# Widening the first top-k threshold search from two to three bits per round, with the candidate counts split between the Vector and Scalar engines

A Trainium2 kernel in raw Bass, reviewed for correctness before it was run.

## The reference

~~~python
import numpy as np
import jax
import jax.numpy as jnp
def _softmax(x, axis=-1):
    return jax.nn.softmax(x, axis=axis)
def _gelu(x):
    return jax.nn.gelu(x, approximate=True)
def _silu(x):
    return jax.nn.silu(x)
def _sigmoid(x):
    return jax.nn.sigmoid(x)
def _layernorm(x, axis=-1, eps=1e-05):
    m = jnp.mean(x, axis=axis, keepdims=True)
    v = jnp.var(x, axis=axis, keepdims=True)
    return (x - m) / jnp.sqrt(v + eps)
def _scatter_add(tgt, idx, src, axis=0):
    return tgt.at[idx].add(src)
def _segment_sum(src, seg, n):
    return jax.ops.segment_sum(src, seg, n)
kernel_name = 'mk_seq_postln_d1_jaxref_r4_0fdc2e'
def setup_inputs(seed: int=0):
    np.random.seed(seed)
    _w = jnp.asarray
    def _L0_attn_setup():
        import jax, jax.numpy as jnp
        import numpy as np
        LN_EPS = 1e-05
        def _phi(x):
            return jax.nn.elu(x) + 1.0
        key = jax.random.key(seed)
        ks = jax.random.split(key, 5)
        B, N, D = (4, 2048, 256)
        s = 1.0 / np.sqrt(D)
        return {'H': jax.random.normal(ks[0], (B, N, D), dtype=jnp.float32), 'W_qkv': jax.random.normal(ks[1], (3 * D, D), dtype=jnp.float32) * s, 'b_qkv': jax.random.normal(ks[2], (3 * D,), dtype=jnp.float32) * 0.01, 'W_proj': jax.random.normal(ks[3], (D, D), dtype=jnp.float32) * s, 'b_proj': jax.random.normal(ks[4], (D,), dtype=jnp.float32) * 0.01, 'gamma': jnp.ones((D,), dtype=jnp.float32), 'beta': jnp.zeros((D,), dtype=jnp.float32)}
    _L0_attn_in = _L0_attn_setup()
    def _L0_ffn_setup():
        import jax, jax.numpy as jnp
        import numpy as np
        B, S, H = (4, 512, 256)
        E = 8
        GS = 2
        NG = E // GS
        F = int(H * 4 * (2.0 / 3.0))
        key = jax.random.key(seed)
        ks = jax.random.split(key, 7)
        sc_h = 1.0 / np.sqrt(H)
        sc_f = 1.0 / np.sqrt(F)
        return {'x': jax.random.normal(ks[0], (B, S, H), dtype=jnp.float32), 'Wr': jax.random.normal(ks[1], (H, E), dtype=jnp.float32) * sc_h, 'br': jnp.zeros((E,), dtype=jnp.float32), 'W_up': jax.random.normal(ks[2], (NG, H, F), dtype=jnp.float32) * sc_h, 'b_up': jax.random.normal(ks[3], (NG, F), dtype=jnp.float32) * 0.01, 'W_down': jax.random.normal(ks[4], (E, F, H), dtype=jnp.float32) * sc_f, 'b_down': jax.random.normal(ks[5], (E, H), dtype=jnp.float32) * 0.01}
    _L0_ffn_in = _L0_ffn_setup()
    _d = {'L0_attn_H': _L0_attn_in['H'], 'L0_attn_W_qkv': _L0_attn_in['W_qkv'], 'L0_attn_b_qkv': _L0_attn_in['b_qkv'], 'L0_attn_W_proj': _L0_attn_in['W_proj'], 'L0_attn_b_proj': _L0_attn_in['b_proj'], 'L0_attn_gamma': _L0_attn_in['gamma'], 'L0_attn_beta': _L0_attn_in['beta'], 'L0_ffn_Wr': _L0_ffn_in['Wr'], 'L0_ffn_br': _L0_ffn_in['br'], 'L0_ffn_W_up': _L0_ffn_in['W_up'], 'L0_ffn_b_up': _L0_ffn_in['b_up'], 'L0_ffn_W_down': _L0_ffn_in['W_down'], 'L0_ffn_b_down': _L0_ffn_in['b_down']}
    _x0 = _d['L0_attn_H']
    _d['L0_attn_H'] = jax.random.normal(jax.random.fold_in(jax.random.key(seed), 1), (1, 4096, 256), dtype=_x0.dtype)
    del _x0
    return _d
def reference(L0_attn_H, L0_attn_W_qkv, L0_attn_b_qkv, L0_attn_W_proj, L0_attn_b_proj, L0_attn_gamma, L0_attn_beta, L0_ffn_Wr, L0_ffn_br, L0_ffn_W_up, L0_ffn_b_up, L0_ffn_W_down, L0_ffn_b_down):
    def _L0_attn_ref(H, W_qkv, b_qkv, W_proj, b_proj, gamma, beta):
        import jax, jax.numpy as jnp
        import numpy as np
        LN_EPS = 1e-05
        def _phi(x):
            return jax.nn.elu(x) + 1.0
        B, N, D = H.shape
        num_heads = 16
        head_dim = D // num_heads
        residual = H
        qkv = jnp.einsum('bnd,ed->bne', H, W_qkv) + b_qkv
        qkv = qkv.reshape(B, N, 3, num_heads, head_dim).transpose(2, 0, 3, 1, 4)
        q, k, v = (qkv[0], qkv[1], qkv[2])
        q = _phi(q)
        k = _phi(k)
        kv = jnp.einsum('bhnd,bhnv->bhdv', k, v)
        k1 = k.sum(axis=2)
        qkv_out = jnp.einsum('bhnd,bhdv->bhnv', q, kv)
        qk1 = jnp.sum(q * k1[:, :, None, :], axis=-1, keepdims=True)
        out = qkv_out / jnp.clip(qk1, 1e-06, None)
        out = out.reshape(B, N, D)
        out = jnp.einsum('bnd,ed->bne', out, W_proj) + b_proj
        mu = out.mean(axis=-1, keepdims=True)
        var = out.var(axis=-1, keepdims=True)
        out = (out - mu) * jax.lax.rsqrt(var + LN_EPS) * gamma + beta
        return out + residual
    def _L0_ffn_ref(x, Wr, br, W_up, b_up, W_down, b_down):
        import jax, jax.numpy as jnp
        import numpy as np
        B, S, H = (4, 512, 256)
        E = 8
        GS = 2
        NG = E // GS
        F = int(H * 4 * (2.0 / 3.0))
        b, s, h = x.shape
        n_tok = b * s
        k = n_tok // E
        xf = x.reshape(n_tok, h)
        logits = xf @ Wr + br
        Sm = jax.nn.softmax(logits, axis=-1)
        G_t, idx_t = jax.lax.top_k(Sm.T, k)
        G = G_t.T
        idx = idx_t.T
        tokens = xf[idx]
        group = jnp.arange(E) // GS
        Wu = W_up[group]
        bu = b_up[group]
        mid = jax.nn.silu(jnp.einsum('keh,ehf->kef', tokens, Wu) + bu)
        out = jnp.einsum('kef,efh->keh', mid, W_down) + b_down
        y = jnp.zeros_like(xf).at[idx].add(G[..., None] * out)
        return y.reshape(b, s, h)
    x = L0_attn_H
    x = _layernorm(x + _L0_attn_ref(x, L0_attn_W_qkv, L0_attn_b_qkv, L0_attn_W_proj, L0_attn_b_proj, L0_attn_gamma, L0_attn_beta), axis=-1)
    x = _layernorm(x + _L0_ffn_ref(x, L0_ffn_Wr, L0_ffn_br, L0_ffn_W_up, L0_ffn_b_up, L0_ffn_W_down, L0_ffn_b_down), axis=-1)
    return x
_drawn_inputs = setup_inputs
def setup_inputs(seed=0):
    import zlib
    import numpy as np
    out = dict(_drawn_inputs(seed))
    spreads = {'L0_attn_gamma': (1.0, 0.2), 'L0_attn_beta': (0.0, 0.1), 'L0_ffn_br': (0.0, 0.1)}
    factors = {'L0_ffn_b_up': 25.214, 'L0_ffn_b_down': 8.0}
    for name, (base, spread) in spreads.items():
        noise = np.random.default_rng([zlib.crc32(name.encode()), seed]).standard_normal(out[name].shape)
        drawn = base * np.exp(spread * noise) if base else spread * noise
        out[name] = jnp.asarray(drawn.astype(out[name].dtype))
    for name, factor in factors.items():
        out[name] = (out[name] * factor).astype(out[name].dtype)
    return out
~~~

## The kernel before

This version passed the check below.

Parts that the change does not touch are left out, as marked.

~~~python
from contextlib import ExitStack
import numpy as np
import concourse.bass as bass
from concourse import mybir
P = 128
ALU = mybir.AluOpType
ACT = mybir.ActivationFunctionType
AX = mybir.AxisListType
F32 = mybir.dt.float32
BF16 = mybir.dt.bfloat16
I32 = mybir.dt.int32
N = 4096
D = 256
C = D // P
HEADS = 16
HD = D // HEADS
HH = HEADS // C
TB = 4
BLK = TB * P
NT = N // P
NB = NT // TB
HALVES = BLK // 2
E = 8
GS = 2
G = E // GS
F = int(D * 4 * (2.0 / 3.0))
FT = -(-F // P)
FR = F - (FT - 1) * P
KSEL = N // E
KT = KSEL // P
EPS = 1e-5
ROW = D + E
HC = D + 2
EH = E // 2
STARTS = 6
CH = 2 * P
BITS = 30
RB = 2
ROUNDS = BITS // RB
LATE = E - GS
NORMS = NT + GS * KT
CROWS = 8
CAND = (1 << RB) - 1
HIGH = (BITS - 16) // RB
LANES = CAND + 2
FIRSTS = 4
ABOVE = float(1 << 17)
RB2 = 3
ROUNDS2 = BITS // RB2
CAND2 = (1 << RB2) - 1
S_SIGN, S_LIMIT, S_ROUND = 0, LANES, LANES + CAND
S_STEP2 = S_ROUND + 2 * LANES * (ROUNDS + 2)
S_ALL = S_STEP2 + ROUNDS2 * CAND2
C_ID, C_HEAD, C_SAME, C_BEFORE, C_IOTA = (P * i for i in range(5))
C_HEAD8 = 5 * P
C_FOUR = C_HEAD8 + HH
C_TILE = C_FOUR + KT
C_PART = C_TILE + NT
C_HALF = C_PART + 1
C_EPS = C_HALF + 2 * TB
C_NEG = C_EPS + 2 * TB
C_PICK = C_NEG + 2 * TB
C_ALL = C_PICK + P
R_BK, R_BP, R_GAMMA, R_BETA = (D * i for i in range(4))
R_BR = 4 * D
W_ALL = 3 * D + E
W_V = 2 * D + E
R_ALL = R_BR + E
PER = N // 2 // P
PARTS = 3
HALF = PER // TB
def constants():
    p = np.arange(P)
    c = np.zeros((P, C_ALL), np.float32)
    c[:, C_ID:C_ID + P] = np.eye(P)
    c[:, C_HEAD:C_HEAD + P] = p[:, None] // HD == p // HD
    tile = p // EH
    order = tile % PER * 2 + tile // PER
    c[:, C_SAME:C_SAME + P] = p[:, None] % EH == p % EH
    c[:, C_BEFORE:C_BEFORE + P] = (p[:, None] % EH == p % EH) & (order[:, None] < order)
    c[:, C_IOTA:C_IOTA + P] = p
    c[:, C_HEAD8:C_HEAD8 + HH] = p[:, None] // HD == np.arange(HH)
    c[:, C_FOUR:C_FOUR + KT] = np.arange(KT)
    c[:, C_TILE:C_TILE + NT] = np.arange(NT)
    c[:, C_PART] = p
    c[:, C_HALF:C_HALF + 2 * TB] = -0.5
    c[:, C_EPS:C_EPS + 2 * TB] = EPS
    c[:, C_NEG:C_NEG + 2 * TB] = -1.0
    c[:, C_PICK:C_PICK + P] = ((p % 32 == 0) & (p // 32 < PARTS))[:, None]
    sign = [1.0] * (CAND + 1) + [-1.0]
    steps = sign + [KSEL - 0.5] * (CAND - 1) + [2.0 * KSEL - N - 1.0]
    for base, bits in ((0, BITS - 16), (1, 16)):
        for r in range(bits // RB + 1):
            step = 1 << (bits - RB * (r + 1)) if r < bits // RB else 0
            start = base if r == 0 else 0
            steps += [step * g for g in sign]
            steps += [start + step * q for q in range(CAND + 1)] + [0.5 - start - step * CAND]
    second = [j << (BITS - RB2 * (r + 1)) for r in range(ROUNDS2) for j in range(1, CAND2 + 1)]
    line = np.concatenate([np.array(steps, np.float32), np.array(second, np.int32).view(np.float32)])
    return c, np.tile(line, (P, 1))
def build(nc, x, xt, xtq, wqkv, bq, bv, wp, wpn, cols, rows, wr, wup, bup, wdn, cst, steps, out):
    with ExitStack() as ctx:
        def sb(name, shape, dt=F32):
            return ctx.enter_context(nc.sbuf_tensor(name, shape, dt))
        def sem(name):
            return ctx.enter_context(nc.semaphore(name))
        table = nc.dram_tensor("table", [N, ROW], F32, kind="Internal").ap()
        ysum = nc.dram_tensor("ysum", [N, D], F32, kind="Internal").ap()
        ps = ctx.enter_context(nc.psum_tensor("ps", [P, 8, 512], F32))
        cs = sb("cs", [P, C_ALL])
        stp = sb("stp", [P, S_ALL])
        rw = sb("rw", [P, R_ALL])
        wqkv_s = sb("wqkv_s", [P, C, W_ALL])
        wp_s = sb("wp_s", [P, C, D + E])
        wpn_s = sb("wpn_s", [P, C, D])
        col_s = sb("col_s", [P, 3, C])
        wp_sum = sb("wp_sum", [P, C])
        wp_mean = sb("wp_mean", [P, C])
        bp_sum = sb("bp_sum", [P, 1])
        bp_mean = sb("bp_mean", [P, 1])
        bp_col = sb("bp_col", [P, C])
        ones = sb("ones", [P, P])
        cw = sb("cw", [P, C, 4, E])
        kr = sb("kr", [P, 4, E])
        wr_s = sb("wr_s", [P, C, E])
        bq_s = sb("bq_s", [P, C])
        bv_s = sb("bv_s", [1, D])
        bup_s = sb("bup_s", [P, G, FT])
        h_all = sb("h_all", [P, NT, HC])
        ht_all = sb("ht_all", [P, C, N])
        heads = sb("heads", [P, NT, D])
        early = heads[:].rearrange("p t d -> p (t d)")
        ht_ring = early[:, 0:2 * C * BLK].rearrange("p (a c n) -> p a c n", a=2, c=C)
        kx, kneg, kexp = (early[:, at * D:(at + 4) * D].rearrange("p (a d) -> p a d", a=2) for at in (8, 12, 16))
        key = early[:, 20 * D:28 * D].rearrange("p (a u d) -> p a u d", a=4, u=2)
        kh = sb("kh", [P, C, HC])
        kht = sb("kht", [P, C, D])
        k1row = sb("k1row", [1, D])
        kvk = sb("kvk", [P, C, P + HH])
# ... lines 140 to 166 left out
        search = qrel[:].rearrange("p c n -> p (c n)").rearrange("p (a n) -> p a n", n=P)
        high_i, low_i = (search[:, a, :].bitcast(I32) for a in range(2))
        high, low, over, low_key, signs = (search[:, a, :] for a in range(2, 7))
        junk = qexp[:].rearrange("p c n -> p (c n)").rearrange("p (a n) -> p a n", n=P)
        cand = sb("cand", [P, LANES])
        ahead = sb("ahead", [P, LANES])
        kept = sb("kept", [P, CAND])
        level = sb("level", [P, 1])
        cnt = sb("cnt", [P, CAND], BF16)
        sv2 = sb("sv2", [P, P])
        cand2 = sb("cand2", [P, CAND2], I32)
# ... lines 178 to 198 left out
        dead = ht_all[:].rearrange("p c n -> p (c n)")
        mid = dead[:, 0:FT * KSEL].rearrange("p (f k) -> p f k", f=FT)
        hot = dead[:, FT * KSEL:FT * KSEL + NT * P // 2].bitcast(BF16).rearrange("p (k s) -> p k s", s=NT)
        iotas = sb("iotas", [P, P, NT], BF16)
        spare = sb("spare", [P, 1])
# ... lines 204 to 210 left out
        xg = sb("xg", [P, 2, KT, ROW])
        xgt = sb("xgt", [P, C, KSEL])
        yb = sb("yb", [P, KT, D])
        y_late = early[:, 0:KT * D].rearrange("p (j d) -> p j d", j=KT)
# ... lines 215 to 277 left out
        s_svmm = sem("s_svmm")
        s_high = sem("s_high")
        s_low = sem("s_low")
        s_key_low = sem("s_key_low")
# ... lines 282 to 339 left out
        block = ctx.enter_context(nc.Block())
        def pair_steps(eng, step):
            for j in range(4):
                step(0, j, "first")
# ... lines 344 to 348 left out
            for j in range(2):
                step(NB // 2, j, "drain")
        def tile_steps(step):
            for n in range(NB + HALF + 2):
                for t in range(TB):
# ... lines 354 to 398 left out
        def _(sp):
# ... lines 400 to 411 left out
            sp.dma_start(cs[:], cst).then_inc(s_wts, 16)
            sp.dma_start(stp[:], steps).then_inc(s_wts, 16)
            for at in (0, W_V):
                sp.dma_start(wqkv_s[:, :, at:at + D],
# ... lines 416 to 485 left out
        def _(pe):
# ... lines 487 to 558 left out
            def turn_tile(row):
                pe.wait_ge(s_turned, row)
                pe.wait_ge(s_att, (PER if row < PER else NT) + 2)
                for c in range(C):
                    mm = pe.transpose(ps[:, 4 + 3 * (row % 2), c * P:(c + 1) * P], heads[:, row, c * P:(c + 1) * P], ident)
# ... lines 564 to 605 left out
            for r in range(ROUNDS):
                pe.wait_ge(s_cnt, r + 1)
                pe.wait_ge(s_sign, r + 1)
                pe.matmul(ps[:, 1, 0:CAND], same[:], cnt[:], start=True, stop=True).then_inc(s_tot, 1)
            def totals_of(h):
                pe.wait_ge(s_sel, h + 1)
# ... lines 612 to 614 left out
            def places_of(h):
                pe.wait_ge(s_pick, 11 * h + 11)
                pe.transpose(ps[:, 7 if h else 0, CH:CH + P], place[:], ident).then_inc(s_pickmm, 1)
            def count_second(r):
                pe.wait_ge(s_cnt2, r + 1)
# ... lines 620 to 642 left out
            def expert(e):
# ... lines 644 to 667 left out
                for j in range(KT):
                    bank = down_bank(e, j)
                    if last:
                        pe.wait_ge(s_y, LATE * KT + (j + 3))
                    elif e < LATE or j < 2:
                        pe.wait_ge(s_y, e * KT + (j + 1))
                    else:
                        pe.wait_ge(s_xt, C * E)
                    for f in range(FT):
                        rows_ = P if f < FT - 1 else FR + 1
                        if j == 0:
                            pe.wait_ge(s_mid, e * FT + (f + 3))
# ... lines 680 to 700 left out
        def _(dve):
            dve.memset(h_all[:, :, D:HC], 1.0).then_inc(s_ones, 1)
            dve.sem_inc(s_kx, 2)
            def center():
# ... lines 705 to 707 left out
                dve.wait_ge(s_center, 1)
                dve.tensor_scalar(bp_mean[:], bp_sum[:], 1.0 / D, None, ALU.mult).then_inc(s_center, 1)
                dve.wait_ge(s_center, 2)
                dve.tensor_scalar(rw[:, R_BP:R_BP + D], rw[:, R_BP:R_BP + D], bp_mean[:, 0:1], None, ALU.subtract).then_inc(s_center, 1)
                dve.wait_ge(s_center, 3)
                dve.tensor_copy(bp_parts[:, 0:D], rw[0:PARTS * 32, R_BP:R_BP + D]).then_inc(s_parts, 1)
# ... lines 714 to 725 left out
            def keys(i, j, kind):
                if has(kind, j, 0):
                    dve.wait_ge(s_kmm, 4 * i + (j + 1))
                    if kind != "first" or j >= 2:
                        dve.wait_ge(s_key, 4 * i + (j - 1))
                    dve.tensor_scalar(xw[:, bass.ds(8 * i + 2 * j, 2), :], ps[:, 4 * (j % 2):4 * (j % 2) + 2, D:D + E], 2.0, None,
                                      ALU.mult).then_inc(s_xw, 1)
                    dve.tensor_tensor(kx[:, j % 2, :].rearrange("p (u d) -> p u d", u=2),
# ... lines 734 to 742 left out
                if kind == "first" and j == 3:
                    split()
                if kind in ("loop", "last"):
                    double(4 * i + (j - 4))
            def double(pair):
# ... lines 748 to 768 left out
            for c in range(C):
                dve.tensor_scalar(kvk[:, c, P:P + HH], cs[:, C_HEAD8:C_HEAD8 + HH], kh[:, c, D:D + 1], None, ALU.mult)
            make_q(0, 0)
            make_q(0, 1)
# ... lines 773 to 775 left out
            def prepare():
# ... lines 777 to 780 left out
                dve.wait_ge(s_center, 4)
                dve.tensor_scalar(wp_mean[:], wp_sum[:], 1.0 / D, None, ALU.mult).then_inc(s_center, 1)
                dve.wait_ge(s_center, 5)
                dve.wait_ge(s_kr, 1)
                for c in range(C):
                    dve.tensor_scalar(wp_s[:, c, 0:D], wp_s[:, c, 0:D], wp_mean[:, c:c + 1], None, ALU.subtract)
                    dve.scalar_tensor_tensor(out=wp_s[:, c, D:D + E], in0=kr[:, 0, :], scalar=wp_mean[:, c:c + 1],
                                             in1=ps[:, 7, (4 + c) * E:(5 + c) * E], op0=ALU.mult, op1=ALU.subtract).then_inc(s_folded, 1)
# ... lines 789 to 791 left out
            def tokens(n, t):
# ... lines 793 to 805 left out
                if attends(n):
                    dve.wait_ge(s_amm, TB * n + (t + 1))
                    bank = ps[:, 2 + t % 2, 0:C * (P + HH)].rearrange("p (c w) -> p c w", c=C)
                    dve.tensor_scalar(den[:, t].rearrange("p (c h) -> p c h", c=C), bank[:, :, P:P + HH], 1e-6, None,
                                      ALU.max).then_inc(s_den, 1)
                    dve.wait_ge(s_den, 2 * TB * n + (2 * t + 1))
                    dve.reciprocal(rden[:, t, :], den[:, t, :]).then_inc(s_den, 1)
                if has_row(n, t, 3):
                    stand(dve, s_st2, tile - 2)
                    dve.bn_aggr(mv[:, tile, 1, :], st[:]).then_inc(s_mv2, 1)
                if attends(n):
                    w = n // HALF
                    j = TB * (n - HALF * w) + t
                    dve.wait_ge(s_den, 2 * TB * n + (2 * t + 2))
                    dve.tensor_tensor(heads[:, PER * w:PER * (w + 1), :].rearrange("p (c h) (j d) -> p c h j d", c=C, j=PER)[:, :, :, j, :],
                                      bank[:, :, 0:P].rearrange("p c (h d) -> p c h d", h=HH),
                                      rden[:, t, :].rearrange("p (c h) -> p c h", c=C).unsqueeze(3).to_broadcast([P, C, HH, HD]),
                                      ALU.mult).then_inc(s_att, 1)
                if n == 0 and t == 1:
                    prepare()
                if prefetches(n) and t >= TB // 2:
                    make_q(n + 1, t - TB // 2)
                if has_row(n, t, 1):
                    u = (t - 1) % TB
                    dve.wait_ge(s_sq, tile)
                    dve.tensor_tensor(zg[:, u, :], ps[:, 5 + u % 2, 0:D], rw[:, R_GAMMA:R_GAMMA + D], ALU.mult).then_inc(s_zg, 1)
            dve.sem_inc(s_att, 2)
            dve.sem_inc(s_zg, 2)
            tile_steps(tokens)
            logit_rows(dve, CROWS, NT)
            wide = [P, NT, E]
            dve.wait_ge(s_lg, 2)
            dve.tensor_reduce(mx[:], lg[:], AX.X, ALU.max).then_inc(s_soft, 1)
            dve.wait_ge(s_soft, 1)
            dve.tensor_tensor(shifted[:], lg[:], mx[:].unsqueeze(2).to_broadcast(wide), ALU.subtract).then_inc(s_soft, 1)
            dve.memset(mid[0:64, FT - 1, :], 1.0).then_inc(s_midone, 1)
            dve.wait_ge(s_exp, 1)
            dve.tensor_reduce(sm[:], lg[:], AX.X, ALU.add).then_inc(s_soft, 1)
            dve.wait_ge(s_soft, 3)
            dve.reciprocal(mx[:], sm[:]).then_inc(s_soft, 1)
            dve.wait_ge(s_soft, 4)
            for h in range(2):
                dve.tensor_tensor(prob[:, h], lg[:, :, EH * h:EH * (h + 1)], mx[:].unsqueeze(2).to_broadcast([P, NT, EH]),
                                  ALU.mult).then_inc(s_prob, 1)
            dve.wait_ge(s_svmm, 1)
            bits = ps[:, 0, 0:P].bitcast(I32)
            dve.tensor_scalar(high_i, bits, 16, None, ALU.arith_shift_right).then_inc(s_high, 1)
            dve.wait_ge(s_high, 1)
            dve.tensor_copy(high, high_i).then_inc(s_high, 1)
            dve.wait_ge(s_high, 2)
            def count(r, values, at):
                for q in range(CAND - 1):
                    last = dve.tensor_scalar(junk[:, q, :], values, at[:, 1 + q:2 + q], 0.0, ALU.is_ge, ALU.add,
                                             accum_out=cnt[:, q:q + 1])
                last.then_inc(s_cnt, 1)
            def step_on(r, line, at):
                now = S_ROUND + 2 * LANES * line
                dve.scalar_tensor_tensor(out=ahead[:], in0=stp[:, S_SIGN:S_SIGN + LANES], scalar=at[:, 0:1],
                                         in1=stp[:, now + 3 * LANES:now + 4 * LANES], op0=ALU.mult, op1=ALU.add).then_inc(s_ahead, 1)
                dve.wait_ge(s_tot, r + 1)
                dve.scalar_tensor_tensor(out=kept[:], in0=ps[:, 1, 0:CAND], scalar=1.0, in1=stp[:, S_LIMIT:S_LIMIT + CAND],
                                         op0=ALU.mult, op1=ALU.is_ge, accum_out=level[:]).then_inc(s_level, 1)
                dve.wait_ge(s_ahead, r + 1)
                dve.wait_ge(s_level, r + 1)
                dve.scalar_tensor_tensor(out=cand[:], in0=stp[:, now:now + LANES], scalar=level[:, 0:1], in1=ahead[:],
                                         op0=ALU.mult, op1=ALU.add).then_inc(s_cand, 1)
                dve.wait_ge(s_cand, r + 1)
            def start_of(line):
                now = S_ROUND + 2 * LANES * line + LANES
                return stp[:, now:now + LANES]
            for r in range(HIGH):
                at = cand[:] if r else start_of(0)
                count(r, high, at)
                if r == 0:
                    dve.tensor_scalar(low_i, bits, 65535, None, ALU.bitwise_and).then_inc(s_low, 1)
                if r == 1:
                    dve.wait_ge(s_low, 1)
                    dve.tensor_scalar(low, low_i, 1.0, None, ALU.add).then_inc(s_low, 1)
                step_on(r, r, at)
            dve.tensor_scalar(over, high, cand[:, 0:1], ABOVE, ALU.is_gt, ALU.mult).then_inc(s_key_low, 1)
            dve.wait_ge(s_low, 2)
            dve.scalar_tensor_tensor(out=low_key, in0=high, scalar=cand[:, 0:1], in1=low,
                                     op0=ALU.is_equal, op1=ALU.mult).then_inc(s_key_low, 1)
            dve.wait_ge(s_key_low, 2)
            dve.tensor_tensor(low_key, low_key, over, ALU.add).then_inc(s_key_low, 1)
            dve.wait_ge(s_key_low, 3)
            for r in range(HIGH, ROUNDS):
                at = cand[:] if r > HIGH else start_of(HIGH + 1)
                count(r, low_key, at)
                step_on(r, r + 1, at)
            def choose(h, values, level_):
                done, bank = 11 * h, 7 if h else 1
                dve.tensor_scalar(above[:], values, level_, 0.0, ALU.is_gt, ALU.add, accum_out=totals[:, 0:1]).then_inc(s_pick, 1)
                dve.tensor_scalar(equal[:], values, level_, 0.0, ALU.is_equal, ALU.add, accum_out=totals[:, 1:2]).then_inc(s_sel, 1)
                dve.wait_ge(s_pick, done + 1)
                dve.tensor_tensor_scan(nabove[:], above[:], above[:], 0.0, ALU.add, ALU.max).then_inc(s_pick, 1)
                dve.wait_ge(s_sel, h + 1)
                dve.tensor_tensor_scan(nequal[:], equal[:], equal[:], 0.0, ALU.add, ALU.max).then_inc(s_pick, 1)
                dve.wait_ge(s_tot, ROUNDS + h + 1)
                dve.tensor_copy(ends[:, 0:3], ps[:, bank, 0:3]).then_inc(s_pick, 1)
                dve.wait_ge(s_pick, done + 4)
                dve.tensor_scalar(ends[:, 3:4], ends[:, 0:1], -1.0, float(KSEL), ALU.mult, ALU.add).then_inc(s_pick, 1)
                dve.wait_ge(s_pick, done + 5)
                dve.tensor_tensor(need[:], ends[:, 3:4], ends[:, 2:3], ALU.subtract).then_inc(s_pick, 1)
                dve.tensor_scalar(capped, nequal[:], ends[:, 2:3], ends[:, 3:4], ALU.add, ALU.min).then_inc(s_pick, 1)
                dve.wait_ge(s_pick, done + 6)
                dve.scalar_tensor_tensor(out=taken, in0=nequal[:], scalar=need[:, 0:1], in1=equal[:],
                                         op0=ALU.is_le, op1=ALU.mult).then_inc(s_pick, 1)
                dve.wait_ge(s_pick, done + 7)
                dve.scalar_tensor_tensor(out=place[:], in0=nabove[:], scalar=ends[:, 1:2], in1=capped,
                                         op0=ALU.add, op1=ALU.add).then_inc(s_pick, 1)
                dve.wait_ge(s_pick, done + 8)
                dve.tensor_tensor(chosen[:], taken, above[:], ALU.add).then_inc(s_pick, 1)
                dve.wait_ge(s_pick, done + 10)
                dve.tensor_tensor(place[:], place[:], chosen[:], ALU.mult).then_inc(s_pick, 1)
                done, bank, half = 5 * h, 7 if h else 0, slice(EH * h, EH * (h + 1))
                dve.wait_ge(s_pickmm, h + 1)
                dve.tensor_scalar(slot_i[:], ps[:, bank, CH:CH + P], -1.0, None, ALU.add).then_inc(s_slot, 1)
                dve.wait_ge(s_slot, done + 1)
                dve.tensor_scalar(part_i[:], slot_i[:], KT.bit_length() - 1, None, ALU.arith_shift_right).then_inc(s_slot, 1)
                dve.tensor_scalar(four_i[:], slot_i[:], KT - 1, None, ALU.bitwise_and).then_inc(s_slot, 1)
                dve.wait_ge(s_slot, done + 3)
                dve.tensor_copy(part_f[:, half, :], part_i[:].rearrange("p (s e) -> p e s", e=EH)).then_inc(s_slot, 1)
                dve.tensor_copy(four_f[:, half, :], four_i[:].rearrange("p (s e) -> p e s", e=EH)).then_inc(s_slot, 1)
                dve.wait_ge(s_slot, done + 5)
            choose(0, low_key, cand[:, 0:1])
            def guess(r):
                dve.wait_ge(s_thr2, r + 1)
# ... lines 934 to 937 left out
                for q in range(CAND2):
                    last = dve.tensor_scalar(junk2[:, q, :], sv2[:], cand2[:, q:q + 1].bitcast(F32), 0.0, ALU.is_ge, ALU.add,
                                             accum_out=cnt2[:, q:q + 1])
                last.then_inc(s_cnt2, 1)
            def settle(r):
                dve.wait_ge(s_tot2, r + 1)
                dve.scalar_tensor_tensor(out=thr2[:, 1:1 + CAND2], in0=ps[:, 7, 0:CAND2], scalar=KSEL - 0.5,
                                         in1=cand2[:].bitcast(F32), op0=ALU.is_ge, op1=ALU.mult).then_inc(s_kept2, 1)
                dve.wait_ge(s_kept2, r + 1)
                dve.tensor_reduce(thr2[:, 0:1], thr2[:], AX.X, ALU.max).then_inc(s_thr2, 1)
            def spread(e):
# ... lines 949 to 953 left out
                dve.tensor_tensor(pay[:, :, 0, :], eq4[:], cs[:, C_TILE:C_TILE + NT].unsqueeze(2).to_broadcast(shape), ALU.mult)
                dve.tensor_scalar(pay[:, :, 1, :], eq4[:], cs[:, C_PART:C_PART + 1], None, ALU.mult)
                pieces = 1 if e else FIRSTS
                for q in range(pieces):
                    at = slice(q * NT // pieces, (q + 1) * NT // pieces)
# ... lines 959 to 966 left out
            def gates(e):
                if e == 0:
                    for j in range(KT):
                        dve.wait_ge(s_first[j], 16)
                else:
                    dve.wait_ge(s_gat[e % 2], 16 * KT * (e // 2 + e % 2))
                dve.tensor_copy(gate[:, e, :].unsqueeze(2), xg[:, e % 2, :, D + e:D + e + 1]).then_inc(s_gate, 1)
            def expert(e):
                if e == 2:
# ... lines 976 to 978 left out
                    spread(e + 2)
                else:
                    if e:
                        spread(e + 2)
# ... lines 983 to 989 left out
                for j in range(KT):
                    if e < 2 and j % 2:
                        guess(4 + 4 * e + j // 2)
                    dve.wait_ge(s_dmm, KT * e + (j + 1))
                    dve.tensor_scalar(yb[:, j, :], ps[:, 4 + j % 2, 0:D], gate[:, e, j:j + 1], None, ALU.mult).then_inc(s_y, 1)
                    if e == 2 and j == 0:
                        numbers(e + 2)
# ... lines 997 to 1015 left out
            def moments(first, row, count):
# ... lines 1017 to 1024 left out
                dve.wait_ge(s_fmv, first + count)
                dve.tensor_scalar(fve[:, at], fmv[:, at, 1], EPS, None, ALU.add).then_inc(s_fve, count)
                dve.tensor_scalar(fneg[:, at], fmv[:, at, 0], -1.0, None, ALU.mult).then_inc(s_fneg, count)
            def block_moments(b):
                dve.wait_ge(s_yin[b], 16)
# ... lines 1030 to 1065 left out
        def _(act):
# ... lines 1067 to 1076 left out
            def queries(n, m):
                act.wait_ge(s_qmm, C * n + (m + 1))
                act.activation(qrel[:, m, :], ps[:, m, :], ACT.Relu, bias=bq_s[:, m:m + 1])
                act.activation(qexp[:, m, :], ps[:, m, :], ACT.Exp, bias=bq_s[:, m:m + 1]).then_inc(s_qread, 1)
            def tokens(n, t):
                tile = TB * (n - HALF) + t
                if has_row(n, t, 0):
                    act.wait_ge(s_turnmm, tile + 1)
                    act.copy(turned[:, t].rearrange("p c k -> p (c k)"), ps[:, 4 + 3 * (tile % 2), 0:C * P]).then_inc(s_turned, 1)
                if has_row(n, t, 1):
                    bank = ps[:, 5 + (t - 1) % 2, :]
                    act.wait_ge(s_zmm, tile)
                    if tile > 1:
                        act.wait_ge(s_sq, tile - 1)
                    act.activation(squares[:], bank[:, 0:D], ACT.Square, scale=1.0 / 16, accum_out=mv[:, tile, 0, 1:2])
                    act.copy(z8[:, tile - 1, :], bank[:, D:D + E]).then_inc(s_sq, 1)
                if has_row(n, t, 5):
                    act.wait_ge(s_shift2, tile - 4)
                    u = (tile - 5) % TB
                    act.wait_ge(s_x1out[u], 32 * ((tile - 5) // TB) + 32)
                    act.activation(x1[:, u, :], us[:, u, :], ACT.Identity, bias=shift2[:, (t - 2) % TB:(t - 2) % TB + 1],
                                   scale=rstd[:, tile - 2, 1:2]).then_inc(s_x1, 1)
                if prefetches(n) and t < C:
                    act.wait_ge(s_q, 2 * n + 2)
                    queries(n + 1, t)
            act.sem_inc(s_turned, 1)
            act.sem_inc(s_x1, TB)
            act.wait_ge(s_wts, 16 * 9)
            for m in range(C):
                queries(0, m)
            tile_steps(tokens)
            act.wait_ge(s_soft, 2)
            act.activation(lg[:], shifted[:], ACT.Exp).then_inc(s_exp, 1)
            act.activation(spare[:], cs[:, C_PART:C_PART + 1], ACT.Silu).then_inc(s_spare, 1)
            for r in range(ROUNDS):
                if r in (0, HIGH):
                    now = S_ROUND + 2 * LANES * (0 if r == 0 else HIGH + 1) + LANES
                    at = stp[:, now:now + LANES]
                else:
                    at = cand[:]
                if r == 0:
                    act.wait_ge(s_high, 2)
                elif r == HIGH:
                    act.wait_ge(s_key_low, 3)
                else:
                    act.wait_ge(s_cand, r)
                with nc.allow_low_precision(reason="even whole numbers to 256"):
                    act.activation(signs, high if r < HIGH else low_key, ACT.Sign, bias=at[:, LANES - 1:LANES],
                                   accum_out=cnt[:, CAND - 1:CAND]).then_inc(s_sign, 1)
            def turn(e):
                act.wait_ge(s_xtmm, e + 1)
                for c in range(C):
                    act.copy(xgt[:, c, :], ps[:, 2 + c, :]).then_inc(s_xt, 1)
            def up(e, f):
                width = P if f < FT - 1 else FR
                act.wait_ge(s_umm, FT * e + (f + 1))
                act.activation(mid[0:width, f, :], ps[0:width, f % 2, :], ACT.Silu,
                               bias=bup_s[0:width, e // GS, f:f + 1]).then_inc(s_mid, 1)
            def expert(e):
                for f in range(FT):
                    up(e, f)
                turn(e + 1)
            act.sem_inc(s_mid, 2)
            turn(0)
            for e in range(LATE):
                expert(e)
            def normed(tile, out_, in_):
                act.wait_ge(s_fnm, tile + 1 if tile < NT else tile + 1 - 2 * TB)
                act.activation(out_, in_, ACT.Identity, bias=fnm[:, tile:tile + 1], scale=frs[:, tile:tile + 1]).then_inc(s_fin, 1)
            def normed_row(tile):
                normed(tile, h_all[:, tile, 0:D], h_all[:, tile, 0:D])
            expert(LATE)
            for tile in range(3 * TB):
                normed_row(tile)
            for f in range(FT):
                up(E - 1, f)
                normed_row(3 * TB + f)
            for tile in range(3 * TB + FT, NT - 2 * TB):
                normed_row(tile)
            for j in range(KT):
                normed(NT + j, o_late[:, 0, j, :], yb[:, j, :])
        @block.gpsimd
        def _(pool):
            def tokens(n, t):
                tile = TB * (n - HALF) + t
                first = 0 if has_row(n, t, 1) else 1
                last = 2 if has_row(n, t, 3) else 1
                if first < last:
                    if last == 2:
                        pool.wait_ge(s_mv2, tile - 2)
                    if first == 0:
                        pool.wait_ge(s_sq, tile)
                    pool.tensor_tensor(ve[:, t, first:last], mv[:, tile, first:last, 1], cs[:, C_EPS:C_EPS + last - first],
                                       ALU.add).then_inc(s_ve, 1)
                    if last == 2:
                        pool.tensor_tensor(nm[:, t:t + 1], mv[:, tile, 1, 0:1], cs[:, C_NEG:C_NEG + 1], ALU.mult).then_inc(s_nm, 1)
                    pool.wait_ge(s_ve, tile)
                    pool.tensor_tensor(rstd[:, tile, first:last], ve[:, t, first:last], cs[:, C_HALF:C_HALF + last - first],
                                       ALU.pow).then_inc(s_rs, 1)
                if last == 2:
                    pool.wait_ge(s_nm, tile - 2)
                    pool.wait_ge(s_rs, tile)
# ... lines 1179 to 1184 left out
            pool.wait_ge(s_wts, 16 * 9)
            pool.tensor_scalar(bp_col[:], col_s[:, 2, :], bp_mean[:, 0:1], None, ALU.subtract).then_inc(s_cw, 1)
            pool.tensor_copy(cw[:, :, 3, :], wr_s[:]).then_inc(s_cw, 1)
            pool.tensor_tensor(cw[:, :, 0, :], wr_s[:], col_s[:, 0, :].unsqueeze(2).to_broadcast([P, C, E]), ALU.mult).then_inc(s_cw, 1)
# ... lines 1189 to 1208 left out
            def gather(e):
# ... lines 1210 to 1213 left out
                for j in range(KT):
                    pool.indirect_dma_start(out=xg[:, e % 2, j, :], out_offset=None, in_=table[:, :],
                                            in_offset=bass.IndirectOffsetOnAxis(ap=idx[:, e, j:j + 1], axis=0)).then_inc(s_gat[e % 2] if e else s_first[j], 16)
            def add_rows(e):
                pool.wait_ge(s_y, KT * e + (KT + 2))
                for j in range(KT):
                    pool.indirect_dma_start(out=ysum[:, :], out_offset=bass.IndirectOffsetOnAxis(ap=idx[:, e, j:j + 1], axis=0),
                                            in_=yb[:, j, :], in_offset=None, compute_op=ALU.add).then_inc(s_add, 16)
            pool.sem_inc(s_ybfree, 2)
            for e in range(2):
# ... lines 1224 to 1237 left out
            def late_rows(k):
                for j in range(KT):
                    pool.indirect_dma_start(out=y_late[:, j, :], out_offset=None, in_=ysum[:, :],
                                            in_offset=bass.IndirectOffsetOnAxis(ap=idx[:, LATE + k, j:j + 1], axis=0)).then_inc(s_ylate, 16)
            pool.wait_ge(s_ybfree, LATE + 2)
# ... lines 1243 to 1248 left out
            for j in range(KT):
                pool.indirect_dma_start(out=ysum[:, :], out_offset=bass.IndirectOffsetOnAxis(ap=idx[:, LATE, j:j + 1], axis=0),
                                        in_=yb[:, j, :], in_offset=None).then_inc(s_into, 16)
            factors(4 * TB, 2 * TB)
            factors(6 * TB, 2 * TB, False)
# ... lines 1254 to 1257 left out
            for j in range(KT):
                pool.wait_ge(s_fin, NT - 2 * TB + j + 1)
                pool.indirect_dma_start(out=out[:, :], out_offset=bass.IndirectOffsetOnAxis(ap=idx[:, LATE, j:j + 1], axis=0),
                                        in_=o_late[:, 0, j, :], in_offset=None).then_inc(s_late, 16)
            for pair in range(KT // 2):
                factors(NT + KT + 2 * pair, 2, False)
            pool.wait_ge(s_late, 16 * KT)
            for j in range(KT):
                pool.wait_ge(s_fin_seventh, j + 1)
                pool.indirect_dma_start(out=out[:, :], out_offset=bass.IndirectOffsetOnAxis(ap=idx[:, E - 1, j:j + 1], axis=0),
                                        in_=o_late[:, 1, j, :], in_offset=None).then_inc(s_late, 16)
def kernel(L0_attn_H, L0_attn_W_qkv, L0_attn_b_qkv, L0_attn_W_proj, L0_attn_b_proj, L0_attn_gamma, L0_attn_beta,
           L0_ffn_Wr, L0_ffn_br, L0_ffn_W_up, L0_ffn_b_up, L0_ffn_W_down, L0_ffn_b_down):
# ... lines 1271 to 1276 left out
    bup[:, :F] = L0_ffn_b_up
    cst, steps = constants()
    wt = np.asarray(L0_attn_W_qkv).T
    xs = x.reshape(PER, 2, P, D).transpose(1, 0, 2, 3).reshape(N, D)
    xq = x.reshape(2, P, PER, D).transpose(0, 2, 1, 3).reshape(N, D)
    ins = {
# ... lines 1283 to 1294 left out
        "bup": bup.reshape(G, FT, P).transpose(2, 0, 1),
        "wdn": np.concatenate([L0_ffn_W_down, np.asarray(L0_ffn_b_down)[:, None, :]], axis=1),
        "cst": cst,
        "steps": steps,
    }
    nc = bacc.Bacc("TRN2", target_bir_lowering=False, num_devices=1)
    arrays, args = {}, []
    for name, a in ins.items():
        a = np.ascontiguousarray(a)
        arrays[name] = a
        args.append(nc.dram_tensor(name, a.shape, mybir.dt.from_np(a.dtype), kind="ExternalInput").ap())
    args.append(nc.dram_tensor("out", (N, D), F32, kind="ExternalOutput").ap())
# ... lines 1307 to 1310 left out
~~~

## The change

The first half's search for the KSEL-th largest gate value now settles three bits per round instead of two, so 30 bits take 10 rounds rather than 15. Each round tests seven candidates: the Vector engine counts four with `is_ge`, and the Scalar engine counts three through the accumulated `Sign` of value minus candidate plus one half. The key is split 15/15 instead of 14/16 so that both halves divide into three-bit digits. The step table, limits and lane layout are rebuilt to match, saving five trips through the DVE, ACT and PE chain.

~~~diff
--- before.py
+++ after.py
@@ -34,16 +34,19 @@
 EH = E // 2
 STARTS = 6
 CH = 2 * P
 BITS = 30
-RB = 2
+RB = 3
 ROUNDS = BITS // RB
 LATE = E - GS
 NORMS = NT + GS * KT
 CROWS = 8
 CAND = (1 << RB) - 1
-HIGH = (BITS - 16) // RB
-LANES = CAND + 2
+LOW = 15
+HIGH = (BITS - LOW) // RB
+SIGNS = 3
+COUNTS = CAND - SIGNS
+LANES = CAND + 1
 FIRSTS = 4
 ABOVE = float(1 << 17)
 RB2 = 3
 ROUNDS2 = BITS // RB2
@@ -86,16 +89,16 @@
     c[:, C_HALF:C_HALF + 2 * TB] = -0.5
     c[:, C_EPS:C_EPS + 2 * TB] = EPS
     c[:, C_NEG:C_NEG + 2 * TB] = -1.0
     c[:, C_PICK:C_PICK + P] = ((p % 32 == 0) & (p // 32 < PARTS))[:, None]
-    sign = [1.0] * (CAND + 1) + [-1.0]
-    steps = sign + [KSEL - 0.5] * (CAND - 1) + [2.0 * KSEL - N - 1.0]
-    for base, bits in ((0, BITS - 16), (1, 16)):
+    sign = [1.0] * (COUNTS + 1) + [-1.0] * SIGNS
+    steps = sign + [KSEL - 0.5] * COUNTS + [2.0 * KSEL - N - 1.0] * SIGNS
+    for base, bits in ((0, BITS - LOW), (1, LOW)):
         for r in range(bits // RB + 1):
             step = 1 << (bits - RB * (r + 1)) if r < bits // RB else 0
             start = base if r == 0 else 0
             steps += [step * g for g in sign]
-            steps += [start + step * q for q in range(CAND + 1)] + [0.5 - start - step * CAND]
+            steps += [start + step * q for q in range(COUNTS + 1)] + [0.5 - start - step * q for q in range(COUNTS + 1, CAND + 1)]
     second = [j << (BITS - RB2 * (r + 1)) for r in range(ROUNDS2) for j in range(1, CAND2 + 1)]
     line = np.concatenate([np.array(steps, np.float32), np.array(second, np.int32).view(np.float32)])
     return c, np.tile(line, (P, 1))
 def build(nc, x, xt, xtq, wqkv, bq, bv, wp, wpn, cols, rows, wr, wup, bup, wdn, cst, steps, out):
@@ -848,14 +851,14 @@
                 dve.tensor_tensor(prob[:, h], lg[:, :, EH * h:EH * (h + 1)], mx[:].unsqueeze(2).to_broadcast([P, NT, EH]),
                                   ALU.mult).then_inc(s_prob, 1)
             dve.wait_ge(s_svmm, 1)
             bits = ps[:, 0, 0:P].bitcast(I32)
-            dve.tensor_scalar(high_i, bits, 16, None, ALU.arith_shift_right).then_inc(s_high, 1)
+            dve.tensor_scalar(high_i, bits, LOW, None, ALU.arith_shift_right).then_inc(s_high, 1)
             dve.wait_ge(s_high, 1)
             dve.tensor_copy(high, high_i).then_inc(s_high, 1)
             dve.wait_ge(s_high, 2)
             def count(r, values, at):
-                for q in range(CAND - 1):
+                for q in range(COUNTS):
                     last = dve.tensor_scalar(junk[:, q, :], values, at[:, 1 + q:2 + q], 0.0, ALU.is_ge, ALU.add,
                                              accum_out=cnt[:, q:q + 1])
                 last.then_inc(s_cnt, 1)
             def step_on(r, line, at):
@@ -876,9 +879,9 @@
             for r in range(HIGH):
                 at = cand[:] if r else start_of(0)
                 count(r, high, at)
                 if r == 0:
-                    dve.tensor_scalar(low_i, bits, 65535, None, ALU.bitwise_and).then_inc(s_low, 1)
+                    dve.tensor_scalar(low_i, bits, (1 << LOW) - 1, None, ALU.bitwise_and).then_inc(s_low, 1)
                 if r == 1:
                     dve.wait_ge(s_low, 1)
                     dve.tensor_scalar(low, low_i, 1.0, None, ALU.add).then_inc(s_low, 1)
                 step_on(r, r, at)
@@ -1120,10 +1123,12 @@
                     act.wait_ge(s_key_low, 3)
                 else:
                     act.wait_ge(s_cand, r)
                 with nc.allow_low_precision(reason="even whole numbers to 256"):
-                    act.activation(signs, high if r < HIGH else low_key, ACT.Sign, bias=at[:, LANES - 1:LANES],
-                                   accum_out=cnt[:, CAND - 1:CAND]).then_inc(s_sign, 1)
+                    for q in range(COUNTS, CAND):
+                        last = act.activation(signs, high if r < HIGH else low_key, ACT.Sign, bias=at[:, 1 + q:2 + q],
+                                              accum_out=cnt[:, q:q + 1])
+                    last.then_inc(s_sign, 1)
             def turn(e):
                 act.wait_ge(s_xtmm, e + 1)
                 for c in range(C):
                     act.copy(xgt[:, c, :], ps[:, 2 + c, :]).then_inc(s_xt, 1)
~~~

## The check

The check is the build for the chip, then a run in the instruction-level simulator with its race detector on. The run must end, and the outputs must be finite and agree with the reference within bounds. The ways it can end:

A. it passes
B. a data race: two accesses to the same memory (SBUF, PSUM or DRAM) that nothing orders, a PSUM bank conflict among them
C. a semaphore race: a wait that different increments can meet, or an increment or clear that is not ordered with a wait and can change what the wait sees
D. deadlock or hang: instructions wait on each other for ever, whether the build finds the cycle, the simulator stops, or the run times out
E. NaN or inf turns up in an output or on the way
F. wrong values: finite, but they differ from the reference by more than the check allows
G. a read of memory that was never written or still holds another tile's data, or an access out of bounds
H. the build refuses the kernel: no space, an operand or instruction that the hardware rules do not allow, or a check of the builder such as low-precision accumulation
I. the chip stops the program with an error

## The review, before the run

**Table and lanes (safe).** The constants become RB=3, ROUNDS=10, CAND=7, HIGH=5, COUNTS=4 and LANES=8.
- `sign` has 5+3=8 entries, and the limits have 4+3=7=CAND.
- Each line holds 8 steps and 5+3 starts. There are 6+6=12 lines, which is ROUNDS+2.
- S_ROUND=15, S_STEP2=207 and S_ALL=277, equal to the length built.
- DVE reads lanes 1..4 and ACT reads lanes 5..7 through `at[:, 1 + q:2 + q]`; none is missed or out of range.

**Search arithmetic (safe).**
- 1.0f shifted right by 15 is 32512, and steps 4096, 512, 64, 8, 1 reach 32767.
- `low` is 1..32768, and the second search spans 1..32768. ABOVE=131072 stays above it.
- A negative lane becomes -(base+step·level)+0.5-next·q, exact in fp32, so Sign never sees zero.
- 2·512-4096-1=-3073 separates 512 hits (-3072) from 511 (-3074).
- Per-partition sums stay within ±128 and are exact in BF16. `allow_low_precision` covers all three activations.

**Semaphores (safe).** Each round still gives one `s_cnt`, one `s_sign`, one `s_tot` and one `s_cand`. Only `last` increments, which covers earlier instructions on an in-order engine. The code already relied on this for `s_cnt` and `s_qread`. `choose` waits on `ROUNDS + h + 1`, which follows the new value.

**Buffers.**
- `junk` views `qexp` as eight slots of 128 columns. `count` now uses slots 0..3, a different slot for each q.
- `cnt` has DVE in bytes 0–7 and ACT in bytes 8–13, with no overlap.
- `cand` is overwritten only after `s_tot`, which follows both `s_cnt` and `s_sign`, so the new bias reads are covered.
- PSUM bank 1 columns 0:7 are written by PE and read after `s_tot`. The next matmul waits on a count made after that read.
- SBUF grows by under 200 bytes per partition. The full total is not visible, but a refusal is unlikely.

**The doubtful place: `signs`.** It is one slot, number 6 of `search`, bound by `high, low, over, low_key, signs = (search[:, a, :] for a in range(2, 7))`. Before, ACT wrote it once per round. Consecutive writes were separated by `act.wait_ge(s_cand, r)`, which follows `s_tot` and so the previous `s_sign`. In the first low round, `s_key_low` gives the same order.

Now `for q in range(COUNTS, CAND)` issues three activations whose main output is the same [128,128] region. No wait stands between them, and only the third increments anything. These are two unordered write-after-write pairs per round, the first in round 0 between q=4 and q=5. Nobody reads `signs`, so the numbers survive, but a race detector looks at accesses, not at whether the bytes matter.

Two parts of the kernel suggest that the detector does not accept issue order on one engine for this.
- The throwaway `squares[:]` is written by ACT each row behind `if tile > 1: act.wait_ge(s_sq, tile - 1)`. ACT itself increments `s_sq`; in the visible code the wait has no other evident purpose than to finish the previous write of `squares`.
- The DVE scratch outputs use `junk[:, q, :]` and `junk2[:, q, :]`, one slot per candidate, although nothing visible reads them. One slot would do if overlapping writes were free.

No visible code writes the same SBUF bytes twice from one engine without a semaphore chain between the writes. The Trainium skill's VectorE page states that pipeline drain is no data-visibility fence for a following instruction on the same engine. That measurement concerns reads after writes, so it supports the doubt without settling this case. Three separate slots, or a self-wait per activation, would close it.

**Least trust:** the repeated output `signs` in the ACT loop. The main way this passes is if the detector exempts same-engine writes that complete in order.

Chances: A 0.27, B 0.62, C 0.01, D 0.02, E 0.01, F 0.03, G 0.01, H 0.02, I 0.01.

Forecast: B.

## The result

The version failed with a data race.

~~~text
RaceCondition: Single-core race (core 0)
WRITE(qrel) without proper synchronization with prior op WRITE(qrel) which is Activation instruction #195, but this WRITE is only synchronized with Activation instructions through #193.
Prior Instruction I-3868 : ACT Activation wait:S[s_high]>=2 out=[dt.float32@qrel_set+768:[[1024, 128], [1, 128]], dt.bfloat16@cnt_set+4:[[7, 128], [1, 1]]] in=[dt.float32@qrel_set+256:[[1024, 128], [1, 128]], dt.float32@stp_set+28:[[277, 128], [1, 1]], 1, 0] func=ActivationFunctionType.Sign 
Current Instruction I-3869 : ACT Activation out=[dt.float32@qrel_set+768:[[1024, 128], [1, 128]], dt.bfloat16@cnt_set+5:[[7, 128], [1, 1]]] in=[dt.float32@qrel_set+256:[[1024, 128], [1, 128]], dt.float32@stp_set+29:[[277, 128], [1, 1]], 1, 0] func=ActivationFunctionType.Sign 
~~~

## The repair

A later version passed the same check. Against the failing version:

~~~diff
--- before.py
+++ after.py
@@ -163,19 +163,19 @@
         bp_parts = sb("bp_parts", [PARTS * 32, D + E], BF16)
         pick_parts = sb("pick_parts", [PARTS * 32, P], BF16)
         lg = sb("lg", [P, NT, E])
         mx = sb("mx", [P, NT])
         sm = sb("sm", [P, NT])
         shifted = sb("shifted", [P, NT, E])
         prob = sb("prob", [P, 2, NT, EH])
         search = qrel[:].rearrange("p c n -> p (c n)").rearrange("p (a n) -> p a n", n=P)
         high_i, low_i = (search[:, a, :].bitcast(I32) for a in range(2))
-        high, low, over, low_key, signs = (search[:, a, :] for a in range(2, 7))
+        high, low, over, low_key = (search[:, a, :] for a in range(2, 6))
         junk = qexp[:].rearrange("p c n -> p (c n)").rearrange("p (a n) -> p a n", n=P)
         cand = sb("cand", [P, LANES])
         ahead = sb("ahead", [P, LANES])
         kept = sb("kept", [P, CAND])
         level = sb("level", [P, 1])
         cnt = sb("cnt", [P, CAND], BF16)
         sv2 = sb("sv2", [P, P])
         cand2 = sb("cand2", [P, CAND2], I32)
         thr2 = sb("thr2", [P, 1 + CAND2])
@@ -1119,19 +1119,19 @@
                     at = cand[:]
                 if r == 0:
                     act.wait_ge(s_high, 2)
                 elif r == HIGH:
                     act.wait_ge(s_key_low, 3)
                 else:
                     act.wait_ge(s_cand, r)
                 with nc.allow_low_precision(reason="even whole numbers to 256"):
                     for q in range(COUNTS, CAND):
-                        last = act.activation(signs, high if r < HIGH else low_key, ACT.Sign, bias=at[:, 1 + q:2 + q],
+                        last = act.activation(junk[:, q, :], high if r < HIGH else low_key, ACT.Sign, bias=at[:, 1 + q:2 + q],
                                               accum_out=cnt[:, q:q + 1])
                     last.then_inc(s_sign, 1)
             def turn(e):
                 act.wait_ge(s_xtmm, e + 1)
                 for c in range(C):
                     act.copy(xgt[:, c, :], ps[:, 2 + c, :]).then_inc(s_xt, 1)
             def up(e, f):
                 width = P if f < FT - 1 else FR
                 act.wait_ge(s_umm, FT * e + (f + 1))
~~~

## Which parts matter

Each of these was run through the same check:

- only the part of the repair at lines 1128 to 1128 (from `last = act.activation(signs, high if r < HIGH else low_key, ACT.Sign, `) of the failing version: passed the check

## Why

**The fault.** The change turns one activation per round into a loop of three that share a main output:

`for q in range(COUNTS, CAND):`
`last = act.activation(signs, high if r < HIGH else low_key, ACT.Sign, bias=at[:, 1 + q:2 + q],`

With COUNTS = 4 and CAND = 7, q runs over 4, 5 and 6. The accumulator output moves with q (`accum_out=cnt[:, q:q + 1]`), but `signs` does not. It is slot 6 of the eight 128-column slots of `search`, which is a view of `qrel`. No wait stands inside the loop, and only `last.then_inc(s_sign, 1)` signals completion.

**Reading the message.** The row step of `qrel_set` is 1024 elements, and both writes start at 768 = 6·128, which is `signs`. The accumulator outputs `cnt_set+4` and `cnt_set+5` are q = 4 and q = 5.

The biases give the round. In round 0, `at` starts at S_ROUND + LANES = 15 + 8 = 23. Lane 1 + 4 is then at 28 and lane 1 + 5 at 29, exactly the two `stp_set` offsets printed. The prior instruction also carries `wait:S[s_high]>=2`, the wait of `r == 0`. So this is the first pair the loop issues.

The current write is "only synchronized with Activation instructions through #193", and the prior write is #195. That fits the code. DVE waits on `s_exp` before it raises `s_high`, so ACT's wait on `s_high` proves the `Exp` on `lg` finished. The `spare` activation follows it, then the q = 4 `Sign`. Counting these as #193, #194 and #195 matches the message, though the numbering itself is not printed. Nothing ACT has waited on proves that #195 has finished writing when q = 5 writes the same bytes.

**Why the version before passed.** It issued one `Sign` activation per round. The next round's waited on `s_cand` (or `s_key_low` in the first low round). Both come after DVE's wait on `s_tot`, and PE waits on `s_sign` before the matmul that raises `s_tot`. That chain still orders one round after another. The three writes within a round had nothing.

**The repair.** The line that matters is the new output `junk[:, q, :]`. Slots 4, 5 and 6 of `qexp` differ from one another and from DVE's slots 0 to 3 in `count`. The next round's rewrite of a slot is ordered by the chain above. Run alone, this one line passed.

The edit that drops `signs` from the unpacking only removes a name that is no longer used. It is not needed for the check.

This is a cure, not a silencing: the overlap is gone and no wait was added. The single increment on `last` was kept, and the version passed. So the checker lets an increment on the last of several ACT instructions cover the earlier ones, while it does not let issue order alone separate two ACT writes of the same bytes.

**Not settled.** A self-wait on ACT between the activations should also order the writes (not run). Nothing else in the version fails this check, since the one-line repair alone passes it.

## On a chip

Probably no harm: the skill's PSUM and TensorE pages say the ScalarE queue is strict FIFO, and no printed line reads `signs`; the repaired kernel also builds with that name removed. The skill's measurement of stale data between back-to-back instructions of one engine concerns reads after writes, so nothing shown measures this write-after-write case on a chip.

## The review in hindsight

The review was right, down to the pair: "the first in round 0 between q=4 and q=5" is what the tool reported. The deciding step was to list every output of the new ACT loop, not only the useful one. It found that `signs` stays fixed while `cnt[:, q:q + 1]` moves, and that "No wait stands between them, and only the third increments anything."

It then looked for evidence of what the detector demands. It found the self-wait `act.wait_ge(s_sq, tile - 1)` before the rewrite of `squares[:]`, and the one-slot-per-candidate `junk[:, q, :]`. Both pointed the right way, and the first remedy it named, separate slots, is what the repair did.

One small slip: it counts "two unordered write-after-write pairs per round". Those are the adjacent pairs; q=4 against q=6 is a third. The forecast does not depend on it.

## What to carry to other kernels

When one Scalar or Vector engine instruction becomes a loop of several, list every output of the instruction, throwaway main outputs beside an `accum_out` included, and check that each moves with the loop index or has a wait or an explicit drain between its writes. The race detector counted two writes of the same bytes by the Scalar engine, with no wait between them, as a race even though they issue in order. Here the semaphore raised by the last ACT instruction of the loop, waited on through PE and DVE, orders the next round after this one, but not the loop's own instructions among themselves. A separate scratch slot per trip cured it here without a further wait; reusing a slot in the next round still needs an ordering, which the existing chain gave.
